# A change to a kernel

A Trainium2 kernel in raw Bass. Each change is traced through the code before it is run; then its result is given, and at the end why.

## The inputs

From the reference program:

~~~python
kernel_name = 'mk_flamingo_gated_d1_seqx_r2_8cf811'
~~~

The reference program's inputs, by name, type and shape:

~~~text
x: float32 [2, 2048, 512]
ctx_1024: float32 [2, 77, 512]
mask_BxS_ff1: float32 [2, 2048]
mask_BxS2_ik0: int32 [2, 77]
g_xattn: float32 [1]
g_ffn: float32 [1]
L0_xattn_Ws: float32 [512, 512]
L0_xattn_W: float32 [512, 512]
L0_xattn_w: float32 [512, 1]
L0_xattn_b: float32 [1, 512]
L0_xattn_Wcw: float32 [1, 512]
L0_xattn_bcw: float32 [1]
L0_xattn_Wcb: float32 [1, 512]
L0_xattn_bcb: float32 [1]
L0_ffn_clip_x: float32 [1]
L0_ffn_clip_down: float32 [1]
L0_ffn_w_gate: float32 [1408, 512]
L0_ffn_w_up: float32 [1408, 512]
L0_ffn_w_down: float32 [512, 1408]
~~~

## The kernel

This version passes the check below.

~~~python
import concourse.bass as bass
from concourse import mybir
from contextlib import ExitStack
def flamingo_gated_block(nc, x, ctx_in, q_mask, g_xattn, g_ffn, Ws, W, w, b, Wcw, bcw, Wcb, bcb,
                         clip_x, clip_down, w_gate, w_up, w_down, out, h_spill):
    f32 = mybir.dt.float32
    bf16 = mybir.dt.bfloat16
    i32 = mybir.dt.int32
    ALU = mybir.AluOpType
    ACT = mybir.ActivationFunctionType
    AX = mybir.AxisListType.X
    B, S, D = x.shape
    T = ctx_in.shape[1]
    I = w_gate.shape[0]
    P = 128
    TILES = B * S // P
    BT = S // P
    EC = D // P
    IC = I // P
    RB = B * S // 512
    BTL = 4
    SLOTS = 6
    SPILLED = RB - SLOTS
    NEG = -1e30
    PAD = -3e38
    EPS = 1e-5
    QMAX = 127.0
    MAGIC = 12582912.0
    PIECES = B * EC * T
    PER_B = EC * T
    UNIT, NSLOT = 2, 4
    RING = UNIT * NSLOT
    NUNIT = -(-PIECES // UNIT)
    EARLY = 2 * UNIT
    KG = -(-T // 32)
    Q4 = 4
    assert S == Q4 * 512 and B == 2 and D == Q4 * P and T <= 32 * KG
    x_rows = x.rearrange("b s d -> (b s) d")
    out_rows = out.rearrange("b s d -> (b s) d")
    x_tiles = x_rows.rearrange("(t p) d -> p t d", p=P)
    stack = ExitStack()
    with stack:
        def sb(name, shape, dt=f32):
            return stack.enter_context(nc.sbuf_tensor(name, shape, dt))
        def sem(name):
            return stack.enter_context(nc.semaphore(name))
        big = sb("big", [P, SLOTS * IC * 512])
        h_slots = big[:, :].rearrange("p (s i r) -> p s i r", s=SLOTS, i=IC)
        R0 = RING * S
        ring = big[:, 0:R0].rearrange("p (s c) -> p s c", s=RING)
        F0 = R0 + EC * S
        xnT = big[:, R0:F0].rearrange("p (k c) -> p k c", k=EC)
        Z0 = F0 + 2 * S
        feat = big[:, F0:Z0].rearrange("p (s c) -> p s c", s=2)
        rho_sb = big[:, Z0:Z0 + KG * 512].rearrange("p (k c) -> p k c", k=KG)
        e_sb = big[:, Z0 + KG * 512:Z0 + 2 * KG * 512].rearrange("p (c n) -> p c n", c=Q4)
        ws_sb = big[:, Z0:Z0 + EC * D].rearrange("p (k e) -> p k e", k=EC)
        txt = big[0:T, Z0 + EC * D:Z0 + EC * D + B * D].rearrange("p (b d) -> p b d", b=B)
        wgu = sb("wgu", [P, EC * 2 * I], bf16)
        wgu8 = wgu[:, :].rearrange("p (j i) -> p j i", j=EC * 2)
        hq = wgu[:, :].rearrange("p (s i r) -> p s i r", s=2, i=IC)
        wd = sb("wd", [P, IC, D], bf16)
        early = wgu[:, :].bitcast(f32)
        late = wd[:, :, :].rearrange("p i d -> p (i d)").bitcast(f32)
        FIT = EC * I // D
        def x_first(i):
            return early[:, i * D:(i + 1) * D] if i < FIT else late[:, (i - FIT) * D:(i - FIT + 1) * D]
        aux = sb("aux", [P, 7680])
        w_sb = aux[:, 0:2048].rearrange("p (k e) -> p k e", k=EC)
        xs = aux[:, 2048:4096].rearrange("p (s c) -> p s c", s=4)
        wstage = aux[:, 4096:4096 + I]
        wq_sb = aux[:, 5504:5504 + I // 2].bitcast(bf16)
        txtT = aux[:, 4096:4096 + EC * B * T].rearrange("p (k n) -> p k n", k=EC)
        wcb_bc = aux[:, 4736:4736 + 2 * EC * P].rearrange("p (c k m) -> p c k m", c=2, k=EC)
        prod = aux[:, 6272:6272 + 2 * Q4 * KG * 32].rearrange("p (c t n) -> p c t n", c=2, t=Q4)
        sd_bc = aux[:, 4096:4608].rearrange("p (k c) -> p k c", k=EC)
        xqT = aux[:, 0:2048].bitcast(bf16).rearrange("p (s k r) -> p s k r", s=2, k=EC)
        xt = aux[:, 2048:3584].rearrange("p (s c) -> p s c", s=3)
        xu = aux[:, 3584:4608].rearrange("p (s c) -> p s c", s=2)
        x1 = aux[:, 3584:5632].rearrange("p (s c) -> p s c", s=4)
        sg = aux[:, 4608:5632].rearrange("p (s c) -> p s c", s=2)
        xq = aux[:, 5632:6144].bitcast(bf16).rearrange("p (s c) -> p s c", s=2)
        y = aux[:, 5632:7168].rearrange("p (s c) -> p s c", s=3)
        scol = aux[:, 7168:7680]
        ident = sb("ident", [P, P])
        identb = sb("identb", [P, P], bf16)
        bcast = sb("bcast", [P, P])
        atxt = sb("atxt", [P, EC, B * T])
        crow = sb("crow", [P, 2, B, KG * 32])
        wslide = sb("wslide", [P, EC, 63])
        rows16 = sb("rows16", [4 * EC, P])
        cols16 = sb("cols16", [P, 4, EC])
        wcol, bcol, cwcol = cols16[:, 0, :], cols16[:, 1, :], cols16[:, 2:4, :]
        scal = sb("scal", [P, 6])
        tg = sb("tg", [P, 2])
        sig = sb("sig", [P, 2])
        silu_warm = sb("silu_warm", [P, 2])
        maski = sb("maski", [P, KG, B], i32)
        negm = sb("negm", [P, KG, B])
        bn = sb("bn", [P, TILES, 6])
        mean = sb("mean", [P, TILES])
        var = sb("var", [P, TILES])
        rstd = sb("rstd", [P, TILES])
        ta = sb("ta", [P, TILES])
        tb = sb("tb", [P, TILES])
        mxn = sb("mxn", [P, TILES])
        mstd = sb("mstd", [P, TILES])
        smx = sb("smx", [P, Q4, Q4])
        block_sums = sb("block_sums", [P, 3, Q4])
        soft = sb("soft", [P, 3, TILES])
        num, den = soft[:, 0:2, :], soft[:, 2, :]
        gate_ws = sb("gate_ws", [P, 2, TILES])
        resA = sb("resA", [P, TILES])
        resB = sb("resB", [P, TILES])
        alpha = sb("alpha", [P, TILES])
        beta = sb("beta", [P, TILES])
        gmax = sb("gmax", [P, 4])
        wsc = sb("wsc", [P, 4])
        sgu = sb("sgu", [P, IC, 2])
        sgux = sb("sgux", [P, IC, 2])
        sd = sb("sd", [P, EC])
        hm = sb("hm", [P, RB * IC])
        ps = stack.enter_context(nc.psum_tensor("ps", [P, 8 * 512], f32))
        def bank(k):
            return ps[:, k * 512:(k + 1) * 512]
        def bankb(k):
            return bank(k).bitcast(bf16)
        TB, FB, WB, AB, SOFTB = (3, 4), (5, 6), (7, 4), (2, 0, 1, 7), (3, 4, 5, 6)
        y_ready = sem("y_ready")
        out_stored = [sem(f"out_stored{k}") for k in range(3)]
        x_in = [sem(f"x_in{k}") for k in range(BT // 2)]
        xs_in = [sem(f"xs_in{k}") for k in range(4)]
        w_in = [sem(f"w_in{k}") for k in range(2)]
        ws_in = [sem(f"ws_in{k}") for k in range(2)]
        text_in = sem("text_in")
        wq_ready = sem("wq_ready")
        wt_in = sem("wt_in")
        alpha_ready = sem("alpha_ready")
        xu_ready = sem("xu_ready")
        xt_in = [sem(f"xt_in{k}") for k in range(3)]
        h_ready = sem("h_ready")
        h_stored = [sem(f"h_stored{k}") for k in range(SPILLED)]
        x1_ready = sem("x1_ready")
        hq_low = sem("hq_low")
        hq_ready = sem("hq_ready")
        h_loaded = [sem(f"h_loaded{k}") for k in range(SPILLED)]
        cols_in = sem("cols_in")
        cols_transposed = sem("cols_transposed")
        cols_ready = sem("cols_ready")
        pool_step = sem("pool_step")
        consts_ready = sem("consts_ready")
        wslide_ready = sem("wslide_ready")
        scal_in = sem("scal_in")
        mask_in = sem("mask_in")
        scored = sem("scored")
        y_scaled = sem("y_scaled")
        gates_ready = sem("gates_ready")
        xn_transposed = sem("xn_transposed")
        projected = sem("projected")
        xnT_ready = sem("xnT_ready")
        feat_ready = sem("feat_ready")
        max_ready = sem("max_ready")
        sums_ready = sem("sums_ready")
        tanh_done = sem("tanh_done")
        shifted = sem("shifted")
        exp_done = sem("exp_done")
        soft_done = sem("soft_done")
        ws_ready = sem("ws_ready")
        xq_ready = sem("xq_ready")
        xq_transposed = sem("xq_transposed")
        up_done = sem("up_done")
        xqT_ready = sem("xqT_ready")
        gate_done = sem("gate_done")
        silu_done = sem("silu_done")
        hscale_ready = sem("hscale_ready")
        hu_ready = sem("hu_ready")
        dve_step = sem("dve_step")
        dve_chain = sem("dve_chain")
        stats_ready = sem("stats_ready")
        xn_ready = sem("xn_ready")
        wc_spread = sem("wc_spread")
        txt_transposed = sem("txt_transposed")
        txt_copied = sem("txt_copied")
        txt_projected = sem("txt_projected")
        atxt_ready = sem("atxt_ready")
        crow_projected = sem("crow_projected")
        crow_ready = sem("crow_ready")
        rho_copied = sem("rho_copied")
        rho_transposed = sem("rho_transposed")
        smx_ready = sem("smx_ready")
        soft_step = sem("soft_step")
        wt_step = sem("wt_step")
        wq_transposed = sem("wq_transposed")
        wq_copied = sem("wq_copied")
        mstd_step = sem("mstd_step")
        sd_spread = sem("sd_spread")
        max_spread = sem("max_spread")
        max_transposed = sem("max_transposed")
        sd_transposed = sem("sd_transposed")
        scol_ready = sem("scol_ready")
        down_done = sem("down_done")
        block = stack.enter_context(nc.Block())
        order2 = list(range(SPILLED, RB)) + list(range(SPILLED))
        slot2 = [rb % SLOTS for rb in range(SPILLED, RB)] + [SPILLED % SLOTS + k for k in range(SPILLED)]
        cuts = ((0, 3), (3, 6), (6, 9), (9, IC))
        NC = len(cuts)
        LAG = RING + 1
        MAX0_AT = {8 + 2 * i: i for i in range(BT)}
        STATS_AT = {84 + 4 * i: i for i in range(BT)}
        CHAIN_AT = 150
        NORM_AT = {172 + 7 * i: i for i in range(BT)}
        MAX1_AT = {at + 2: i for at, i in NORM_AT.items()}
        COPY_AT = {at + LAG: i for at, i in NORM_AT.items()}
        FEAT_AT = {}
        for ph in range(1, B * EC):
            first = (ph - 1) * T
            turns = {3: (2, 4, 14, 16), 4: (14, 16, 30, 58)}.get(ph, (24, 26, 38, 40))
            for part in range(Q4):
                FEAT_AT[first + turns[part]] = (ph, part)
        FEAT_COPY_AT = {at + LAG: f for at, f in FEAT_AT.items()}
        JOBS = [("gu", i) for i in range(IC)] + [("d", i) for i in range(EC)]
        NJOB = len(JOBS)
        QUANT_AT = dict(zip((50, 64, 80, 96, 112, 128, 200, 220, 262, 365, 378, 400, 445, 475, 522), range(NJOB)))
        WT_AT = {at + 1: j for at, j in QUANT_AT.items()}
        WCOPY_AT = {at + 1 + LAG: j for at, j in QUANT_AT.items()}
        WT_BYTES = [16 if kind == "d" else 32 for kind, _ in JOBS]
        RHO_AT = PER_B + RING
        SHIFT_AT = {PER_B + 14 + 3 * c: c for c in range(Q4)}
        EXP_AFTER = {(PER_B + 14 + 3 * c) // UNIT + 2: c for c in range(Q4)}
        SUMS_AT = {PER_B + 38 + 4 * c: c for c in range(Q4)}
        MSTD_AT, SD_AT = 530, 545
        def store_out(sp, n):
            rb, j = order2[n // 4], n % 4
            sp.wait_ge(y_ready, n + 1)
            sp.dma_start(out_rows[(4 * rb + j) * P:(4 * rb + j + 1) * P, :], y[:, n % 3, :])\
              .then_inc(out_stored[n % 3], 16)
        @block.sync
        def _(sp):
            def x_pair(g):
                for i in (2 * g, 2 * g + 1):
                    sp.dma_start(x_first(i), x_rows[i * P:(i + 1) * P, :]).then_inc(x_in[g], 16)
            def text_weights(part, cols):
                sp.dma_start(ws_sb[:, :, cols], Ws.rearrange("(k p) e -> p k e", p=P)[:, :, cols]).then_inc(ws_in[part], 16)
            def feat_weights(part, cols):
                sp.dma_start(w_sb[:, :, cols], W.rearrange("(k p) e -> p k e", p=P)[:, :, cols]).then_inc(w_in[part], 16)
            sp.dma_start(rows16[0:EC, :], w.rearrange("(k p) o -> k (p o)", p=P)).then_inc(cols_in, 16)
            for c, src in enumerate((b, Wcw, Wcb)):
                sp.dma_start(rows16[EC * (c + 1):EC * (c + 2), :], src.rearrange("o (k p) -> (o k) p", p=P))\
                  .then_inc(cols_in, 16)
            sp.dma_start(txt, ctx_in.rearrange("b t d -> t b d")).then_inc(text_in, 16)
            x_pair(0)
            x_pair(1)
            text_weights(0, slice(0, P))
            feat_weights(0, slice(0, P))
            for g in range(2, BT // 2):
                x_pair(g)
            text_weights(1, slice(P, D))
            feat_weights(1, slice(P, D))
            def x_again(n):
                i = n % BT
                sp.dma_start(xs[:, i % 4, :], x_rows[(BT + i) * P:(BT + i + 1) * P, :]).then_inc(xs_in[i % 4], 16)
            def weight_in(job):
                kind, row = JOBS[job]
                if kind == "d":
                    sp.dma_start(wstage[:, :], w_down[row * P:(row + 1) * P, :]).then_inc(wt_in, 16)
                else:
                    sp.dma_start(wstage[:, 0:D], w_gate[row * P:(row + 1) * P, :]).then_inc(wt_in, 16)
                    sp.dma_start(wstage[:, D:2 * D], w_up[row * P:(row + 1) * P, :]).then_inc(wt_in, 16)
            for n in range(4):
                x_again(n)
            sp.wait_ge(crow_projected, 1)
            weight_in(0)
            for p in range(PIECES):
                if p in STATS_AT:
                    i = STATS_AT[p]
                    sp.wait_ge(stats_ready, BT + i + 1)
                    x_again(i + 4)
                if p in MAX1_AT and MAX1_AT[p] + 4 < BT:
                    i = MAX1_AT[p]
                    sp.wait_ge(max_ready, i + 1)
                    sp.wait_ge(xn_transposed, BT + i + 1)
                    x_again(i + 4)
                if p in QUANT_AT and QUANT_AT[p] + 1 < NJOB:
                    sp.wait_ge(wq_ready, QUANT_AT[p] + 1)
                    weight_in(QUANT_AT[p] + 1)
            sp.wait_ge(max_ready, BT)
            sp.wait_ge(xn_transposed, TILES)
            for n in range(TILES):
                if n >= 3:
                    sp.wait_ge(xu_ready, n - 2)
                sp.dma_start(xt[:, n % 3, :], x_rows[n * P:(n + 1) * P, :]).then_inc(xt_in[n % 3], 16)
                r, c = n // 4 - 2, n % 4
                if 0 <= r < SPILLED:
                    sp.wait_ge(h_ready, IC * (r + 1))
                    cut = slice(*cuts[c])
                    sp.dma_start(h_spill[r][:, cut, :], h_slots[:, r, cut, :]).then_inc(h_stored[r], 16)
            for n in range(TILES):
                q, j = n // 4, n % 4
                rb = order2[q]
                m = TILES + n
                sp.wait_ge(x1_ready, n - 2) if n >= 3 else sp.wait_ge(xu_ready, TILES - 2 + n)
                sp.dma_start(xt[:, m % 3, :], x_rows[(4 * rb + j) * P:(4 * rb + j + 1) * P, :])\
                  .then_inc(xt_in[m % 3], 16)
                if n >= 2:
                    store_out(sp, n - 2)
                k, c = (q - 1) // 2, 2 * ((q - 1) % 2) + j // 2
                if q >= 1 and k < SPILLED and j % 2 == 0:
                    if c == 0:
                        sp.wait_ge(h_stored[k], 16 * NC)
                    sp.wait_ge(hq_ready, 4 * (k + 1))
                    cut = slice(*cuts[c])
                    sp.dma_start(h_slots[:, slot2[k], cut, :], h_spill[k][:, cut, :]).then_inc(h_loaded[k], 16)
            for n in range(TILES - 2, TILES):
                store_out(sp, n)
            for s in range(3):
                sp.wait_ge(out_stored[s], 16 * len(range(s, TILES, 3)))
        @block.gpsimd
        def _(pool):
            nc.gpsimd.memset(ident[:, :], 0.0).then_inc(pool_step, 1)
            nc.gpsimd.memset(wslide[:, :, :], 0.0).then_inc(pool_step, 1)
            pool.wait_ge(pool_step, 2)
            nc.gpsimd.affine_select(out=ident[:, :], in_=ident[:, :], compare_op=ALU.not_equal, fill=1.0,
                                    base=0, pattern=[[-1, P]], channel_multiplier=1).then_inc(pool_step, 1)
            pool.wait_ge(pool_step, 3)
            nc.gpsimd.tensor_copy(identb[:, :], ident[:, :]).then_inc(consts_ready, 1)
            nc.gpsimd.memset(crow[:, :, :, :], 0.0).then_inc(consts_ready, 1)
            pool.wait_ge(cols_ready, 1)
            nc.gpsimd.tensor_copy(wslide[:, :, 31:32], wcol.unsqueeze(2)).then_inc(wslide_ready, 1)
            for c, src in enumerate((g_xattn, g_ffn, clip_x, clip_down, bcw, bcb)):
                pool.dma_start(scal[:, c:c + 1], src.partition_broadcast(P)).then_inc(scal_in, 16)
            for part in range(Q4):
                for k in range(KG):
                    n = min(32, T - 32 * k)
                    pool.dma_start(maski[32 * part:32 * part + n, k, :], q_mask[:, 32 * k:32 * k + n].rearrange("b g -> g b"),
                                   allow_slow_non_contiguous=True).then_inc(mask_in, 16)
        @block.scalar
        def _(act):
            def copy_first(i):
                act.wait_ge(xn_transposed, i + 1)
                nc.scalar.activation(xnT[:, :, i * P:(i + 1) * P], bank(TB[i % 2]).rearrange("p (k c) -> p k c", k=EC),
                                     ACT.Identity).then_inc(xnT_ready, 1)
            def copy_feat_first(part):
                act.wait_ge(projected, part + 1)
                nc.scalar.activation(feat[:, 0, part * 512:(part + 1) * 512], bank(FB[part % 2]), ACT.Identity)\
                  .then_inc(feat_ready, 1)
            def early_tanh(part):
                act.wait_ge(feat_ready, part + 1)
                act.wait_ge(atxt_ready, 1)
                cols = slice(part * 512, (part + 1) * 512)
                for t in range(EARLY):
                    last = nc.scalar.activation(ring[:, t, cols], feat[:, 0, cols], ACT.Tanh, bias=atxt[:, 0, t:t + 1])
                    if part == Q4 - 1 and t % UNIT == UNIT - 1:
                        last.then_inc(tanh_done, 1)
            for i in range(4):
                copy_first(i)
            copy_feat_first(0)
            for part in range(1, Q4):
                for i in range(4 * part, 4 * part + 4):
                    copy_first(i)
                early_tanh(part - 1)
                copy_feat_first(part)
            early_tanh(Q4 - 1)
            act.wait_ge(scal_in, 96)
            nc.scalar.activation(tg[:, :], scal[:, 0:2], ACT.Tanh)
            nc.scalar.activation(sig[:, :], scal[:, 2:4], ACT.Exp, scale=-1.0).then_inc(gates_ready, 1)
            def exp_scores(bt, c):
                act.wait_ge(shifted, Q4 * bt + c + 1)
                nc.scalar.activation(e_sb[:, c, :], e_sb[:, c, :], ACT.Exp).then_inc(exp_done, 1)
            for u in range(EARLY // UNIT, NUNIT):
                n = min(UNIT, PIECES - u * UNIT)
                at = UNIT * (u % NSLOT)
                act.wait_ge(sums_ready, u * UNIT + n - EARLY)
                nc.scalar.activation(ring[:, at:at + n, :], ring[:, at:at + n, :], ACT.Tanh).then_inc(tanh_done, 1)
                if u in EXP_AFTER:
                    exp_scores(0, EXP_AFTER[u])
            for c in range(Q4):
                exp_scores(1, c)
            act.wait_ge(soft_done, 1)
            for c in range(2):
                last = nc.scalar.activation(gate_ws[:, c, :], num[:, c, :], ACT.Tanh, bias=scal[:, 4 + c:5 + c])
            last.then_inc(ws_ready, 1)
            act.wait_ge(gates_ready, 1)
            nc.scalar.activation(silu_warm[:, :], tg[:, :], ACT.Silu)
            act.wait_ge(alpha_ready, 1)
            def scale_x(n):
                act.wait_ge(xt_in[n % 3], 16 * (n // 3 + 1))
                if n >= 2:
                    act.wait_ge(xq_ready, n - 1)
                nc.scalar.activation(xu[:, n % 2, :], xt[:, n % 3, :], ACT.Identity, bias=beta[:, n:n + 1],
                                     scale=alpha[:, n:n + 1]).then_inc(xu_ready, 1)
            def copy_xqT(n):
                rb, j = n // 4, n % 4
                act.wait_ge(xq_transposed, n + 1)
                if rb >= 2 and j == 0:
                    act.wait_ge(up_done, IC * (rb - 1))
                nc.scalar.activation(xqT[:, rb % 2, :, j * P:(j + 1) * P],
                                     bankb(6 + n % 2)[:, 0:D].rearrange("p (k c) -> p k c", k=EC),
                                     ACT.Identity).then_inc(xqT_ready, 1)
            scale_x(0)
            for n in range(4):
                if n + 1 < 4:
                    scale_x(n + 1)
                copy_xqT(n)
            for rb in range(RB):
                for i in range(IC):
                    m = rb * IC + i
                    if rb + 1 < RB and i in (0, 2, 4, 6):
                        scale_x(4 * (rb + 1) + i // 2)
                    act.wait_ge(gate_done, m + 1)
                    if m >= 2:
                        act.wait_ge(h_ready, m - 1)
                    nc.scalar.activation(sg[:, m % 2, :], bank(m % 3), ACT.Silu, scale=sgux[:, i, 0:1])\
                      .then_inc(silu_done, 1)
                    if rb + 1 < RB and i in (3, 5, 7, 9):
                        copy_xqT(4 * (rb + 1) + i // 2 - 1)
            act.wait_ge(hscale_ready, 1)
            def scale_h(q, j):
                if q >= SLOTS and j == 0:
                    act.wait_ge(h_loaded[q - SLOTS], 16 * NC)
                part = h_slots[:, slot2[q], :, j * P:(j + 1) * P]
                nc.scalar.activation(part, part, ACT.Copy, scale=gmax[:, 3:4], bias=MAGIC).then_inc(hu_ready, 1)
            def residual(n):
                m = TILES + n
                rb, j = order2[n // 4], n % 4
                g = 4 * rb + j
                act.wait_ge(xt_in[m % 3], 16 * (m // 3 + 1))
                if n >= 4:
                    act.wait_ge(y_ready, n - 3)
                nc.scalar.activation(x1[:, n % 4, :], xt[:, m % 3, :], ACT.Identity, bias=resB[:, g:g + 1],
                                     scale=resA[:, g:g + 1]).then_inc(x1_ready, 1)
            for j in range(4):
                scale_h(0, j)
            for q in range(RB):
                for j in range(4):
                    if q + 1 < RB:
                        scale_h(q + 1, j)
                    residual(4 * q + j)
        @block.vector
        def _(dve):
            steps = [0]
            def link(ins):
                steps[0] += 1
                ins.then_inc(dve_step, 1)
                dve.wait_ge(dve_step, steps[0])
            v = nc.vector
            def move(dst, src):
                return v.tensor_scalar(dst, src, 1.0, None, ALU.mult)
            def chained(lead, ops):
                for k, op in enumerate(ops):
                    if k:
                        dve.wait_ge(dve_chain, lead + k)
                    ins = op()
                    ins.then_inc(dve_chain, 1)
            def rsqrt_ops(o, a, tmp):
                ops = [lambda: v.tensor_scalar(tmp.bitcast(i32), a.bitcast(i32), 1, None, ALU.logical_shift_right),
                       lambda: v.tensor_scalar(o.bitcast(i32), tmp.bitcast(i32), -1.0, float(0x5f3759df),
                                               ALU.mult, ALU.add)]
                for _ in range(3):
                    ops += [lambda: v.tensor_tensor(tmp, o, o, ALU.mult),
                            lambda: v.scalar_tensor_tensor(tmp, tmp, -0.5, a, ALU.mult, ALU.mult),
                            lambda: v.scalar_tensor_tensor(o, tmp, 1.5, o, ALU.add, ALU.mult)]
                return ops
            def mean_rstd_ops(s):
                st, mn, vr, rs, a, c = bn[:, s, :], mean[:, s], var[:, s], rstd[:, s], ta[:, s], tb[:, s]
                return [lambda: v.tensor_tensor(mn, st[:, :, 1], st[:, :, 4], ALU.add),
                        lambda: v.tensor_scalar(mn, mn, 0.5, None, ALU.mult),
                        lambda: v.tensor_tensor(a, st[:, :, 1], st[:, :, 4], ALU.subtract),
                        lambda: v.scalar_tensor_tensor(a, a, 0.25, a, ALU.mult, ALU.mult),
                        lambda: v.tensor_tensor(c, st[:, :, 2], st[:, :, 5], ALU.add),
                        lambda: v.scalar_tensor_tensor(vr, c, 1.0 / D, a, ALU.mult, ALU.add),
                        lambda: v.tensor_scalar(c, vr, EPS, None, ALU.add)] + rsqrt_ops(rs, c, a)
            STAT = 7 + 2 + 3 * 3
            def stats_of(src, i):
                v.bn_stats(bn[:, i, :], src).then_inc(stats_ready, 1)
            def block_stats(first, n, turn):
                dve.wait_ge(stats_ready, first + n)
                chained(STAT * turn, mean_rstd_ops(slice(first, first + n)))
            def normalise(buf, i, turn):
                dve.wait_ge(dve_chain, STAT * (turn + 1))
                v.tensor_scalar(buf, buf, mean[:, i:i + 1], rstd[:, i:i + 1], ALU.subtract, ALU.mult)\
                 .then_inc(xn_ready, 1)
            def row_max(buf, i):
                dve.wait_ge(xn_ready, i + 1)
                return v.tensor_reduce(mxn[:, i:i + 1], buf, AX, ALU.max, apply_absolute_value=True)
            v.memset(negm[:, :, :], PAD)
            dve.wait_ge(cols_transposed, 1)
            v.tensor_copy(cols16[:, :, :], bank(7)[:, 0:4 * EC].rearrange("p (c k) -> p c k", c=4))\
             .then_inc(cols_ready, 1)
            dve.wait_ge(txt_transposed, 1)
            v.tensor_copy(txtT[:, 0:2, :], bank(0)[:, 0:2 * B * T].rearrange("p (k n) -> p k n", k=2))
            v.tensor_copy(txtT[:, 2:4, :], bank(1)[:, 0:2 * B * T].rearrange("p (k n) -> p k n", k=2))\
             .then_inc(txt_copied, 1)
            def first_stats(g0, g1, turn):
                for g in range(g0, g1):
                    dve.wait_ge(x_in[g], 32)
                    for i in (2 * g, 2 * g + 1):
                        stats_of(x_first(i), i)
                block_stats(2 * g0, 2 * (g1 - g0), turn)
                for i in range(2 * g0, 2 * g1):
                    normalise(x_first(i), i, turn)
            def text_bias(e):
                dve.wait_ge(txt_projected, e + 1)
                v.tensor_scalar(atxt[:, e, :], bank(AB[e])[:, 0:B * T],
                                bcol[:, e:e + 1], None, ALU.add).then_inc(atxt_ready, 1)
            first_stats(0, 2, 0)
            first_stats(2, 4, 1)
            text_bias(0)
            first_stats(4, BT // 2, 2)
            dve.wait_ge(cols_ready, 1)
            v.tensor_copy(wcb_bc, cwcol.unsqueeze(3).to_broadcast([P, 2, EC, P])).then_inc(wc_spread, 1)
            dve.wait_ge(mask_in, 16 * Q4 * KG)
            full = T // 32
            v.tensor_scalar(negm[:, 0:full, :], maski[:, 0:full, :], -NEG, NEG, ALU.mult, ALU.add)
            for part in range(Q4):
                rows = slice(32 * part, 32 * part + T - 32 * full)
                v.tensor_scalar(negm[rows, full:KG, :], maski[rows, full:KG, :], -NEG, NEG, ALU.mult, ALU.add)
            for e in range(1, EC):
                text_bias(e)
            dve.wait_ge(crow_projected, 1)
            dve.wait_ge(consts_ready, 2)
            v.tensor_copy(crow[:, :, :, 0:T], bank(TB[0])[:, 0:2 * B * T].rearrange("p (c b t) -> p c b t", c=2, b=B))\
             .then_inc(crow_ready, 1)
            def add_text(p):
                ph, t = p // T, p % T
                bt, e = ph // EC, ph % EC
                if p >= RING:
                    dve.wait_ge(scored, p - RING + 1)
                v.tensor_scalar(ring[:, p % RING, :], feat[:, ph % 2, :], atxt[:, e, bt * T + t:bt * T + t + 1], None,
                                ALU.add).then_inc(sums_ready, 1)
            def copy_xnT(i):
                dve.wait_ge(xn_transposed, BT + i + 1)
                dve.wait_ge(projected, Q4 * EC)
                v.tensor_copy(xnT[:, :, i * P:(i + 1) * P], bank(TB[i % 2]).rearrange("p (k c) -> p k c", k=EC))\
                 .then_inc(xnT_ready, 1)
            def copy_feat(ph, part):
                n = Q4 * ph + part
                dve.wait_ge(projected, n + 1)
                move(feat[:, ph % 2, part * 512:(part + 1) * 512], bank(FB[n % 2])).then_inc(feat_ready, 1)
            def soft_rho(bt):
                dve.wait_ge(scored, PER_B * (bt + 1))
                for k in range(KG):
                    v.tensor_scalar(rho_sb[:, k, :], bank(k), negm[:, k, bt:bt + 1], None, ALU.add).then_inc(rho_copied, 1)
            def by_tile(t):
                return t.rearrange("p (k r g) -> p r k g", k=KG, r=Q4)
            def soft_shift(bt, c):
                n = Q4 * bt + c
                dve.wait_ge(rho_transposed, n + 1)
                scores = by_tile(bank(SOFTB[c])[:, 0:KG * P])
                v.tensor_reduce(smx[:, c, :], scores, mybir.AxisListType.XY, ALU.max).then_inc(smx_ready, 1)
                dve.wait_ge(smx_ready, n + 1)
                v.tensor_tensor(e_sb[:, c, :].rearrange("p (r k g) -> p r k g", r=Q4, k=KG), scores,
                                smx[:, c, :].unsqueeze(2).unsqueeze(3).to_broadcast([P, Q4, KG, 32]),
                                ALU.subtract).then_inc(shifted, 1)
            def soft_sums(bt, c):
                n = Q4 * bt + c
                dve.wait_ge(exp_done, n + 1)
                e3 = e_sb[:, c, :].rearrange("p (r t) -> p r t", r=Q4)
                cr = crow[:, :, bt, :]
                v.tensor_tensor(prod, e3.unsqueeze(1).to_broadcast([P, 2, Q4, KG * 32]),
                                cr.unsqueeze(2).to_broadcast([P, 2, Q4, KG * 32]), ALU.mult).then_inc(soft_step, 1)
                if n:
                    dve.wait_ge(soft_step, 3 * n)
                v.tensor_reduce(block_sums[:, 2, :], e3, AX, ALU.add)
                dve.wait_ge(soft_step, 3 * n + 1)
                v.tensor_reduce(block_sums[:, 0:2, :], prod, AX, ALU.add).then_inc(soft_step, 1)
                dve.wait_ge(soft_step, 3 * n + 2)
                tiles = soft[:, :, BT * bt:BT * (bt + 1)].rearrange("p n (r c) -> p n r c", c=Q4)
                move(tiles[:, :, :, c], block_sums[:, :, :]).then_inc(soft_step, 1)
            def quantise_weights(job):
                kind, row = JOBS[job]
                parts, width = (1, I) if kind == "d" else (2, 2 * D)
                lead = 4 * job
                step = width // parts
                whole = wstage[:, 0:width]
                dve.wait_ge(wt_in, sum(WT_BYTES[:job + 1]))
                def scaled():
                    for c in range(parts):
                        part = wstage[:, c * step:(c + 1) * step]
                        last = v.tensor_scalar(part, part, wsc[:, 2 + c:3 + c], MAGIC, ALU.mult, ALU.add)
                    return last
                for k, op in enumerate((
                        lambda: v.tensor_reduce(wsc[:, 0:parts], whole.rearrange("p (c d) -> p c d", c=parts), AX,
                                                ALU.max, apply_absolute_value=True),
                        lambda: v.tensor_scalar(wsc[:, 0:parts], wsc[:, 0:parts], 1.0 / QMAX, None, ALU.mult),
                        lambda: v.reciprocal(wsc[:, 2:2 + parts], wsc[:, 0:parts]),
                        scaled)):
                    if k:
                        dve.wait_ge(wt_step, lead + k)
                    op().then_inc(wt_step, 1)
                dve.wait_ge(wt_step, lead + 4)
                if job:
                    dve.wait_ge(wq_transposed, job)
                v.tensor_scalar(wq_sb[:, 0:width], whole, MAGIC, QMAX, ALU.subtract, ALU.min).then_inc(wq_ready, 1)
                if kind == "d":
                    move(sd[:, row:row + 1], wsc[:, 0:1])
                else:
                    move(sgu[:, row, :], wsc[:, 0:2])
            def copy_weights(job):
                kind, row = JOBS[job]
                cols = slice(row * P, (row + 1) * P)
                dve.wait_ge(wq_transposed, job + 1)
                if kind == "d":
                    move(wd[:, 0:8, cols], bankb(WB[0]).rearrange("p (j c) -> p j c", j=8))
                    move(wd[:, 8:IC, cols], bankb(WB[1])[:, 0:(IC - 8) * P]
                         .rearrange("p (j c) -> p j c", j=IC - 8)).then_inc(wq_copied, 1)
                else:
                    move(wgu8[:, :, cols], bankb(WB[0]).rearrange("p (j c) -> p j c", j=2 * EC)).then_inc(wq_copied, 1)
            for p in range(EARLY, PIECES):
                if p in MAX0_AT:
                    i = MAX0_AT[p]
                    row_max(x_first(i), i)
                if p in STATS_AT:
                    i = STATS_AT[p]
                    dve.wait_ge(xs_in[i % 4], 16 * (i // 4 + 1))
                    stats_of(xs[:, i % 4, :], BT + i)
                if p == CHAIN_AT:
                    block_stats(BT, BT, 3)
                if p in COPY_AT:
                    copy_xnT(COPY_AT[p])
                if p in NORM_AT:
                    i = NORM_AT[p]
                    dve.wait_ge(xs_in[i % 4], 16 * (BT // 4 + i // 4 + 1))
                    normalise(xs[:, i % 4, :], BT + i, 3)
                if p in MAX1_AT:
                    i = MAX1_AT[p]
                    row_max(xs[:, i % 4, :], BT + i).then_inc(max_ready, 1)
                if p in FEAT_COPY_AT:
                    ph, part = FEAT_COPY_AT[p]
                    copy_feat(ph, part)
                if p in WCOPY_AT:
                    copy_weights(WCOPY_AT[p])
                if p in QUANT_AT:
                    quantise_weights(QUANT_AT[p])
                if p == RHO_AT:
                    soft_rho(0)
                if p in SHIFT_AT:
                    soft_shift(0, SHIFT_AT[p])
                if p in SUMS_AT:
                    soft_sums(0, SUMS_AT[p])
                if p == MSTD_AT:
                    v.tensor_scalar(mstd[:, :], var[:, :], EPS, None, ALU.add).then_inc(mstd_step, 1)
                    dve.wait_ge(mstd_step, 1)
                    v.tensor_tensor(mstd[:, :], mstd[:, :], rstd[:, :], ALU.mult).then_inc(mstd_step, 1)
                    dve.wait_ge(mstd_step, 2)
                    v.tensor_tensor(mstd[:, :], mstd[:, :], mxn[:, :], ALU.mult)
                    dve.wait_ge(gates_ready, 1)
                    v.tensor_scalar(sig[:, :], sig[:, :], 1.0, None, ALU.add).then_inc(mstd_step, 1)
                    dve.wait_ge(mstd_step, 3)
                    v.reciprocal(sig[:, :], sig[:, :])
                if p == SD_AT:
                    v.tensor_copy(sd_bc, sd[:, :].unsqueeze(2).to_broadcast([P, EC, P])).then_inc(sd_spread, 1)
                if p == SD_AT + LAG + 1:
                    dve.wait_ge(sd_transposed, 1)
                    v.tensor_copy(scol, bank(TB[0])).then_inc(scol_ready, 1)
                if p % T == 0:
                    dve.wait_ge(feat_ready, Q4 * (p // T + 1))
                if p == EARLY:
                    dve.wait_ge(feat_ready, Q4)
                    dve.wait_ge(atxt_ready, EC)
                add_text(p)
            soft_rho(1)
            for c in range(Q4):
                soft_shift(1, c)
            for c in range(Q4):
                soft_sums(1, c)
            dve.wait_ge(soft_step, 3 * Q4 * B)
            link(v.reciprocal(den[:, :], den[:, :]))
            v.tensor_tensor(num[:, :, :], num[:, :, :], den[:, :].unsqueeze(1).to_broadcast([P, 2, TILES]), ALU.mult)\
             .then_inc(soft_done, 1)
            dve.wait_ge(ws_ready, 1)
            link(v.tensor_tensor(ta[:, :], gate_ws[:, 0, :], rstd[:, :], ALU.mult))
            link(v.tensor_scalar(resA[:, :], ta[:, :], tg[:, 0:1], 1.0, ALU.mult, ALU.add))
            link(v.tensor_tensor(resB[:, :], resA[:, :], resA[:, :], ALU.mult))
            link(v.tensor_tensor(resB[:, :], resB[:, :], var[:, :], ALU.mult))
            link(v.tensor_scalar(resB[:, :], resB[:, :], EPS, None, ALU.add))
            for op in rsqrt_ops(alpha[:, :], resB[:, :], tb[:, :]):
                link(op())
            link(v.tensor_tensor(alpha[:, :], alpha[:, :], resA[:, :], ALU.mult))
            link(v.tensor_tensor(tb[:, :], mstd[:, :], alpha[:, :], ALU.mult))
            def scale_of(src, c, turn):
                link(v.tensor_reduce(gmax[:, 0:1], src, AX, ALU.max, apply_absolute_value=True))
                v.tensor_copy(bcast[:, :], gmax[:, 0:1].to_broadcast([P, P])).then_inc(max_spread, 1)
                dve.wait_ge(max_transposed, turn)
                link(v.tensor_reduce(gmax[:, 1:2], bank(6)[:, 0:P], AX, ALU.max))
                link(v.tensor_scalar(gmax[:, 2:3], gmax[:, 1:2], sig[:, c:c + 1], 1.0 / QMAX, ALU.mult, ALU.mult))
                link(v.reciprocal(gmax[:, 3:4], gmax[:, 2:3]))
            scale_of(tb[:, :], 0, 1)
            link(v.tensor_scalar(alpha[:, :], alpha[:, :], gmax[:, 3:4], None, ALU.mult))
            link(v.scalar_tensor_tensor(beta[:, :], mean[:, :], -1.0, alpha[:, :], ALU.mult, ALU.mult))
            v.tensor_scalar(sgux[:, :, :], sgu[:, :, :], gmax[:, 2:3], None, ALU.mult).then_inc(alpha_ready, 1)
            def quantise_x(n):
                dve.wait_ge(xu_ready, n + 1)
                link(v.tensor_scalar(xu[:, n % 2, :], xu[:, n % 2, :], MAGIC, MAGIC + QMAX, ALU.add, ALU.min))
                if n >= 2:
                    dve.wait_ge(xq_transposed, n - 1)
                v.tensor_scalar(xq[:, n % 2, :], xu[:, n % 2, :], MAGIC - QMAX - 1.0, MAGIC, ALU.max, ALU.subtract)\
                 .then_inc(xq_ready, 1)
            for n in range(4):
                quantise_x(n)
            link(v.tensor_tensor(tb[:, :], ta[:, :], mean[:, :], ALU.mult))
            link(v.tensor_tensor(tb[:, :], gate_ws[:, 1, :], tb[:, :], ALU.subtract))
            link(v.tensor_scalar(resB[:, :], tb[:, :], tg[:, 0:1], None, ALU.mult))
            for rb in range(RB):
                for i in range(IC):
                    m = rb * IC + i
                    if rb + 1 < RB and i in (1, 3, 5, 7):
                        quantise_x(4 * (rb + 1) + i // 2)
                    dve.wait_ge(silu_done, m + 1)
                    dve.wait_ge(up_done, m + 1)
                    if rb >= SLOTS and i == 0:
                        dve.wait_ge(h_stored[rb - SLOTS], 16 * NC)
                    v.scalar_tensor_tensor(h_slots[:, rb % SLOTS, i, :], bank(3 + m % 3), sgux[:, i, 1:2],
                                           sg[:, m % 2, :], ALU.mult, ALU.mult).then_inc(h_ready, 1)
                    dve.wait_ge(h_ready, m + 1)
                    v.tensor_reduce(hm[:, m:m + 1], h_slots[:, rb % SLOTS, i, :], AX, ALU.max,
                                    apply_absolute_value=True).then_inc(dve_step, 1)
                    steps[0] += 1
            dve.wait_ge(dve_step, steps[0])
            scale_of(hm[:, :], 1, 2)
            v.tensor_scalar(scol, scol, gmax[:, 2:3], tg[:, 1:2], ALU.mult, ALU.mult).then_inc(hscale_ready, 1)
            dve.wait_ge(hscale_ready, 1)
            def clip_low(q, j):
                rows = slice(j * P, (j + 1) * P)
                dve.wait_ge(hu_ready, 4 * q + j + 1)
                if q >= 2:
                    dve.wait_ge(down_done, 4 * (q - 2) + j + 1)
                v.tensor_scalar(hq[:, q % 2, :, rows], h_slots[:, slot2[q], :, rows], MAGIC - QMAX - 1.0, MAGIC,
                                ALU.max, ALU.subtract).then_inc(hq_low, 1)
            def clip_high(q, j):
                rows = slice(j * P, (j + 1) * P)
                dve.wait_ge(hq_low, 4 * q + j + 1)
                v.tensor_scalar(hq[:, q % 2, :, rows], hq[:, q % 2, :, rows], QMAX, None, ALU.min)\
                 .then_inc(hq_ready, 1)
            for j in range(4):
                clip_low(0, j)
                clip_high(0, j)
            for q in range(RB):
                for j in range(4):
                    n = 4 * q + j
                    if q + 1 < RB:
                        clip_low(q + 1, j)
                    dve.wait_ge(down_done, n + 1)
                    if n >= 3:
                        dve.wait_ge(out_stored[n % 3], 16 * (n // 3))
                    v.tensor_tensor(y[:, n % 3, :], bank(n % 6), scol, ALU.mult).then_inc(y_scaled, 1)
                    if q + 1 < RB:
                        clip_high(q + 1, j)
                    dve.wait_ge(y_scaled, n + 1)
                    dve.wait_ge(x1_ready, n + 1)
                    v.tensor_tensor(y[:, n % 3, :], y[:, n % 3, :], x1[:, n % 4, :], ALU.add).then_inc(y_ready, 1)
        @block.tensor
        def _(pe):
            mm = nc.tensor.matmul
            def transpose_rows(buf, i):
                pe.wait_ge(xn_ready, i + 1)
                if i >= 2:
                    pe.wait_ge(xnT_ready, i - 1)
                for k in range(EC):
                    last = nc.tensor.transpose(bank(TB[i % 2])[:, k * P:(k + 1) * P], buf[:, k * P:(k + 1) * P], ident[:, :])
                last.then_inc(xn_transposed, 1)
            def project(ph, part):
                n, e = Q4 * ph + part, ph % EC
                pe.wait_ge(xnT_ready, BT * (ph // EC) + 4 * (part + 1))
                if n >= 2:
                    pe.wait_ge(feat_ready, n - 1)
                for k in range(EC):
                    last = mm(bank(FB[n % 2]), w_sb[:, k, e * P:(e + 1) * P], xnT[:, k, part * 512:(part + 1) * 512],
                              start=(k == 0), stop=(k == EC - 1))
                last.then_inc(projected, 1)
            def project_text(e):
                for k in range(EC):
                    last = mm(bank(AB[e])[:, 0:B * T], ws_sb[:, k, e * P:(e + 1) * P],
                              txtT[:, k, :], start=(k == 0), stop=(k == EC - 1))
                last.then_inc(txt_projected, 1)
            pe.wait_ge(consts_ready, 1)
            pe.wait_ge(cols_in, 64)
            nc.tensor.transpose(bank(7)[:, 0:4 * EC], rows16[:, :], ident[0:4 * EC, 0:4 * EC])\
              .then_inc(cols_transposed, 1)
            pe.wait_ge(text_in, 16)
            for k in range(EC):
                for bt in range(B):
                    col = (k % 2) * B * T + bt * T
                    last = nc.tensor.transpose(bank(k // 2)[:, col:col + T], txt[:, bt, k * P:(k + 1) * P],
                                               ident[0:T, 0:T])
            last.then_inc(txt_transposed, 1)
            for i in range(4):
                transpose_rows(x_first(i), i)
            pe.wait_ge(w_in[0], 16)
            project(0, 0)
            pe.wait_ge(txt_copied, 1)
            pe.wait_ge(ws_in[0], 16)
            project_text(0)
            for part in range(1, Q4):
                for i in range(4 * part, 4 * part + 4):
                    transpose_rows(x_first(i), i)
                project(0, part)
            pe.wait_ge(atxt_ready, 1)
            pe.wait_ge(ws_in[1], 16)
            for e in range(1, EC):
                project_text(e)
            pe.wait_ge(wc_spread, 1)
            pe.wait_ge(xnT_ready, BT)
            for c in range(2):
                for k in range(EC):
                    last = mm(bank(TB[0])[:, c * B * T:(c + 1) * B * T], wcb_bc[:, c, k, :], txtT[:, k, :],
                              start=(k == 0), stop=(k == EC - 1))
            last.then_inc(crow_projected, 1)
            pe.wait_ge(wslide_ready, 1)
            pe.wait_ge(atxt_ready, EC)
            pe.wait_ge(w_in[1], 16)
            def score(p):
                e, t = p // T % EC, p % T
                k, g = t // 32, t % 32
                if p % UNIT == 0:
                    pe.wait_ge(tanh_done, p // UNIT + 1)
                for part in range(Q4):
                    last = mm(bank(k)[32 * part:32 * part + 32, :], wslide[:, e, 31 - g:63 - g],
                              ring[:, p % RING, part * 512:(part + 1) * 512], start=(e == 0 and g == 0), stop=True,
                              skip_group_check=True)
                last.then_inc(scored, 1)
            def transpose_scores(bt, c):
                for k in range(KG):
                    last = nc.tensor.transpose(bank(SOFTB[c])[:, k * P:(k + 1) * P], rho_sb[:, k, c * P:(c + 1) * P],
                                               ident[:, :])
                last.then_inc(rho_transposed, 1)
            def transpose_weights(job):
                kind, _ = JOBS[job]
                pe.wait_ge(wq_ready, job + 1)
                if job:
                    pe.wait_ge(wq_copied, job)
                if kind == "d":
                    chunks = [(c // 8, (c % 8) * P, c * P) for c in range(IC)]
                else:
                    chunks = [(0, (2 * k + g) * P, g * D + k * P) for k in range(EC) for g in range(2)]
                for bk, col, src in chunks:
                    last = nc.tensor.transpose(bankb(WB[bk])[:, col:col + P], wq_sb[:, src:src + P], identb[:, :])
                last.then_inc(wq_transposed, 1)
            for p in range(PIECES):
                if p in NORM_AT:
                    if NORM_AT[p] == 0:
                        pe.wait_ge(crow_ready, 1)
                    transpose_rows(xs[:, NORM_AT[p] % 4, :], BT + NORM_AT[p])
                if p in FEAT_AT:
                    ph, part = FEAT_AT[p]
                    if ph == EC + 1 and part == 0:
                        pe.wait_ge(shifted, Q4)
                    project(ph, part)
                if p in WT_AT:
                    transpose_weights(WT_AT[p])
                if p == SD_AT + 1:
                    pe.wait_ge(sd_spread, 1)
                    for j in range(EC):
                        last = nc.tensor.transpose(bank(TB[0])[:, j * P:(j + 1) * P], sd_bc[:, j, :], ident[:, :])
                    last.then_inc(sd_transposed, 1)
                if p == PER_B:
                    pe.wait_ge(rho_copied, KG)
                if PER_B < p <= PER_B + Q4:
                    transpose_scores(0, p - PER_B - 1)
                score(p)
            pe.wait_ge(scol_ready, 1)
            pe.wait_ge(wq_copied, NJOB)
            pe.wait_ge(feat_ready, Q4 * B * EC)
            pe.wait_ge(rho_copied, 2 * KG)
            for c in range(Q4):
                transpose_scores(1, c)
            pe.wait_ge(max_spread, 1)
            nc.tensor.transpose(bank(6)[:, 0:P], bcast[:, :], ident[:, :]).then_inc(max_transposed, 1)
            FIRST_STEPS = 3
            def transpose_xq(n):
                pe.wait_ge(xq_ready, n + 1)
                if n >= 2:
                    pe.wait_ge(xqT_ready, n - 1)
                for k in range(EC):
                    last = nc.tensor.transpose(bankb(6 + n % 2)[:, k * P:(k + 1) * P],
                                               xq[:, n % 2, k * P:(k + 1) * P], identb[:, :])
                last.then_inc(xq_transposed, 1)
            pe.wait_ge(alpha_ready, 1)
            pe.wait_ge(wq_copied, IC + EC)
            def first_rows(t):
                pe.wait_ge(xqT_ready, t + 1)
                cols = slice(t * P, (t + 1) * P)
                for i in range(FIRST_STEPS):
                    for g in range(2):
                        for k in range(EC):
                            last = mm(bank(3 * g + i)[:, cols], wgu8[:, 2 * k + g, i * P:(i + 1) * P],
                                      xqT[:, 0, k, cols], start=(k == 0), stop=(k == EC - 1))
                        if t == BTL - 1:
                            last.then_inc(up_done if g else gate_done, 1)
            pe.wait_ge(scol_ready, 1)
            transpose_xq(0)
            for t in range(1, BTL):
                transpose_xq(t)
                first_rows(t - 1)
            first_rows(BTL - 1)
            for rb in range(RB):
                pe.wait_ge(xqT_ready, 4 * (rb + 1))
                for i in range(FIRST_STEPS if rb == 0 else 0, IC):
                    m = rb * IC + i
                    for g in range(2):
                        if m >= 3:
                            pe.wait_ge(silu_done if g == 0 else h_ready, m - 2)
                        for k in range(EC):
                            last = mm(bank(3 * g + m % 3), wgu8[:, 2 * k + g, i * P:(i + 1) * P],
                                      xqT[:, rb % 2, k, :], start=(k == 0), stop=(k == EC - 1))
                        last.then_inc(up_done if g else gate_done, 1)
                    turns = (4, 5, 7, 9) if rb == 0 else (2, 4, 6, 8)
                    if rb + 1 < RB and i in turns:
                        transpose_xq(4 * (rb + 1) + turns.index(i))
            pe.wait_ge(max_spread, 2)
            nc.tensor.transpose(bank(6)[:, 0:P], bcast[:, :], ident[:, :]).then_inc(max_transposed, 1)
            pe.wait_ge(hscale_ready, 1)
            for q in range(RB):
                for j in range(4):
                    n = 4 * q + j
                    if n >= 6:
                        pe.wait_ge(y_scaled, n - 5)
                    pe.wait_ge(hq_ready, n + 1)
                    for i in range(IC):
                        last = mm(bank(n % 6), hq[:, q % 2, i, j * P:(j + 1) * P], wd[:, i, :],
                                  start=(i == 0), stop=(i == IC - 1))
                    last.then_inc(down_done, 1)
_INS = ['x', 'ctx_1024', 'mask_BxS2_ik0', 'g_xattn', 'g_ffn', 'L0_xattn_Ws', 'L0_xattn_W', 'L0_xattn_w',
        'L0_xattn_b', 'L0_xattn_Wcw', 'L0_xattn_bcw', 'L0_xattn_Wcb', 'L0_xattn_bcb', 'L0_ffn_clip_x',
        'L0_ffn_clip_down', 'L0_ffn_w_gate', 'L0_ffn_w_up', 'L0_ffn_w_down']
def kernel(**inputs):
    import numpy as _np
    import concourse.bacc as _bacc
    from concourse import mybir as _mybir
    from concourse.bass_utils import run_bass_kernel_spmd as _run
    nc = _bacc.Bacc("TRN2", target_bir_lowering=False, num_devices=1)
    arrays, args = {}, []
    for name in _INS:
        a = _np.ascontiguousarray(inputs[name])
        arrays[f"in_{name}_dram"] = a
        args.append(nc.dram_tensor(f"in_{name}_dram", a.shape, _mybir.dt.from_np(a.dtype), kind="ExternalInput").ap())
    shape = arrays["in_x_dram"].shape
    out = nc.dram_tensor("out_0_dram", shape, _mybir.dt.float32, kind="ExternalOutput").ap()
    ffn = arrays["in_L0_ffn_w_gate_dram"].shape[0]
    spill = nc.dram_tensor("hidden_spill", (2, 128, ffn // 128, 512), _mybir.dt.float32, kind="Internal").ap()
    flamingo_gated_block(nc, *args, out, spill)
    r = _run(nc, [arrays], core_ids=[0])
    return r.results[0]["out_0_dram"]
~~~

## The check

Each version is built for the chip and then run in the instruction-level simulator with its race detector on. The run must end, and the outputs must be finite and agree with the reference within bounds. A version can fail by a data race, a semaphore race, a deadlock, NaN or inf, wrong values, a read of memory that it has not written, or a refusal by the build. The simulator fills memory that was never written with NaN and refuses most reads of bytes that still belong to an earlier tile.

## Change 1, to the kernel above

~~~diff
--- before.py
+++ after.py
@@ -28,7 +28,7 @@
     MAGIC = 12582912.0
     PIECES = B * EC * T
     PER_B = EC * T
-    UNIT, NSLOT = 2, 4
+    UNIT, NSLOT = 4, 2
     RING = UNIT * NSLOT
     NUNIT = -(-PIECES // UNIT)
     EARLY = 2 * UNIT
~~~

### Trace

1. The diff has one hunk with one line: `UNIT, NSLOT = 2, 4` becomes `UNIT, NSLOT = 4, 2`. Through it `RING` stays 8. `EARLY = 2 * UNIT` goes from 4 to 8, `NUNIT` halves, and `EXP_AFTER` gets new keys. The semaphores concerned are `tanh_done`, `sums_ready`, `scored`, `exp_done` and `shifted`; the buffers are `ring` and `e_sb`.

2. Sizes first. `txtT` starts at 4096 and `wcb_bc` at 4736, and EC*B*T = 616 with EC = 4, B = 2 and T = 77 fits between them. Then KG = 3, PER_B = 308, PIECES = 616 and NUNIT = 154. `wq_sb` at 5504 gives I = 1408 and IC = 11.

3. Do the first ring trips still fit? `early_tanh` now writes t = 0..7, all inside the 8 slots of `ring`, columns below `R0`, which no other early view shares. On the last part, `t % UNIT == UNIT - 1` holds at t = 3 and 7, so `tanh_done` reaches 2. `score(0)` waits for 1 and `score(4)` for 2. The vector loop starts at p = 8; `add_text(8)` goes to slot 0 after `scored` >= 1. That closes the write-after-read on slot 0.

4. Does the scalar unit loop match? It starts at u = 2, with `at = 4 * (u % 2)` = 0 and a wait for `sums_ready` >= 2*4 + 4 - 8 = 4, which is pieces 8..11 in slots 0..3. At u = 3 it is slots 4..7 and count 8. The last, u = 153, waits for 608, which equals the 608 sums made for p = 8..615. Counts agree.

5. Does a larger unit close a cycle with full EARLY = RING? `add_text(4u+3)` needs `scored` >= 4u-4, whose last piece 4u-5 is in unit u-2, already given its tanh. No cycle there. `MAX0_AT` begins at 8, still inside `range(EARLY, PIECES)`, so no row maximum is lost.

6. Do the lagged copies hold? The tensor engine at piece `at` needs tanh of the unit holding at-1, hence sums up to at most at+2; the vector engine collects at `at + 9`, having issued sums through at+8. Feature, `xnT` and weight copies therefore have room. At `RHO_AT` = 316 the wait for `scored` >= 308 needs sums only through 307, and the tensor engine at p = 308 is then released by `rho_copied`.

7. Next the derived dictionary: `EXP_AFTER = {(PER_B + 14 + 3 * c) // UNIT + 2: c for c in range(Q4)}`. For c = 0, 322//4 + 2 = 82. For c = 1, 325//4 + 2 = 83. For c = 2, 328//4 + 2 = 84. For c = 3, 331//4 + 2 = 84. Two entries share key 84, and the later one wins: {82: 0, 83: 1, 84: 3}. With the former UNIT of 2 the keys were 163, 164, 166, 167, all distinct.

8. So `exp_scores(0, 2)` is never emitted. At u = 82 the scalar engine has waited for `sums_ready` 324 (p through 331), so the shifts at 322, 325, 328 and 331 are reachable, and the three remaining exponentials run. `exp_done` stands at 3.

9. Does anything else raise `exp_done`? Only `exp_scores(1, c)`, issued after the whole unit loop. On the vector engine, `SUMS_AT` is 346, 350, 354, 358. `soft_sums(0, 2)` at 354 passes on the count of 3, reading an unexponentiated `e_sb[:, 2, :]`; that read is ordered, as the third increment follows `shifted` >= 4. At 358 `soft_sums(0, 3)` executes `dve.wait_ge(exp_done, n + 1)` with n = 3, requiring 4.

10. Can the scalar engine get past its loop to supply the fourth? The vector engine stops before `add_text(358)`, with `sums_ready` = 350. Unit 88 waits for 348 and passes; unit 89 waits for 352 and never does. The Trainium skill gives the scalar and vector queues as strict FIFO, so neither engine jumps its wait. The tensor engine then starves on `tanh_done`.

11. Ranking: the wrong softmax column of step 9 comes first in time but yields no output, since the run cannot end. The stall at p = 358 occurs on every schedule. No race or build refusal was found before it. The forecast is a hang.

Verdict before the run: it deadlocks (chance of passing: 2 in 100).

### Result

The version produced NaN or inf.

~~~text
NonfiniteError: block_sums has 512 nonfinite elements, 33.33333333333333%
~~~

## Trying a fix

Steps 7 to 9 found it. The 512 nonfinite elements fit `block_sums[:, 2, :]`, 128 * 4, in `soft_sums(0, 2)`: nineteen `PAD` columns of -3e38, never exponentiated, sum to -inf. That comes before p = 358. Each c needs its own key in `EXP_AFTER`.

~~~diff
--- before.py
+++ after.py
@@ -227,5 +227,5 @@
         RHO_AT = PER_B + RING
         SHIFT_AT = {PER_B + 14 + 3 * c: c for c in range(Q4)}
-        EXP_AFTER = {(PER_B + 14 + 3 * c) // UNIT + 2: c for c in range(Q4)}
+        EXP_AFTER = {(PER_B + 14) // UNIT + 2 + c: c for c in range(Q4)}
         SUMS_AT = {PER_B + 38 + 4 * c: c for c in range(Q4)}
         MSTD_AT, SD_AT = 530, 545
~~~

The keys become 82, 83, 84 and 85, so all four exponentials run in order. Unit 82 + c waits for 324 + 4c sums, while the vector engine has 338 + 4c when it reaches `soft_sums(0, c)`, and every shift precedes its exponential. No new cycle appears. The remaining risk is a fault hidden past p = 354; the lagged copies and ring waits recount cleanly, so it weighs little. Chance of passing: 92 in 100.

The patched version passed the check.

The run confirms that four distinct keys cure the fault with `UNIT` still 4; the stall of step 10 did not appear either. No chip ran it. The exponential of column 3 now follows unit 85 instead of 84, and nothing of the change is given up. "Each c needs its own key in `EXP_AFTER`" is too strict: a list of columns under one key would also emit both.

## Why change 1 failed

The rule comes from the code: a dict keeps one value per key, so schedule positions divided by `UNIT` stay distinct for certain only if they lie at least `UNIT` apart. The shifts lie 3 apart, which protected them at 2 and not at 4. A chip would be harmed too, since the missing instruction is missing there, and the later wait for a fourth `exp_done` could not be met (not run).

The trace in hindsight. Steps 7 to 9 found the collision, the missing exponential and the unexponentiated read. Step 9 did not ask what values the column held. Step 11 then set it aside because it "yields no output", assuming that only a finished run could show it, though the check lists NaN or inf as a failure of its own.

The memset of `negm` to `PAD` and the sum over KG*32 = 96 columns with T = 77 would have shown the overflow: two padded columns already exceed the fp32 range. Piece 354 comes before the wait at 358, so step 11's own ordering put this fault first.

The stall of step 10 follows from the code: 350 sums against unit 89's 352. It was not reached, because the nonfinite sum was reported first. The buffer offset in step 2 strictly gives only an upper bound for T.

To carry over. When a changed unit size feeds integer-divided schedule keys, list the keys for duplicates. If a step drops out, carry sentinel values such as `PAD` through the next reads before ranking a later hang first.
